# A change to a kernel

A Trainium2 kernel in raw Bass. Each change is traced through the code before it is run; then its result is given, and at the end why.

## The inputs

From the reference program:

~~~python
kernel_name = 'mk_seq_preln_d1_jaxref_r8_0c1830'
~~~

The reference program's inputs, by name, type and shape:

~~~text
L0_attn_x: float32 [8, 512, 128]
L0_attn_Wq: float32 [6, 128, 128]
L0_attn_Wk: float32 [6, 128, 128]
L0_attn_bq: float32 [6, 128]
L0_attn_bk: float32 [6, 128]
L0_attn_ln1_w: float32 [6, 128]
L0_attn_ln1_b: float32 [6, 128]
L0_attn_ln2_w: float32 [6, 128]
L0_attn_ln2_b: float32 [6, 128]
L0_attn_ln3_w: float32 [6, 128]
L0_attn_ln3_b: float32 [6, 128]
L0_attn_W1: float32 [6, 512, 128]
L0_attn_b1: float32 [6, 512]
L0_attn_W2: float32 [6, 128, 512]
L0_attn_b2: float32 [6, 128]
L0_ffn_w1_w: float32 [512, 128]
L0_ffn_w1_s: float32 [512]
L0_ffn_w2_w: float32 [512, 128]
L0_ffn_w2_s: float32 [512]
L0_ffn_h1_w: float32 [512, 512]
L0_ffn_h1_s: float32 [512]
L0_ffn_h2_w: float32 [512, 512]
L0_ffn_h2_s: float32 [512]
L0_ffn_w3_w: float32 [128, 512]
L0_ffn_w3_s: float32 [128]
~~~

## The kernel

This version passes the check below. Parts that the changes do not touch are left out, as marked.

~~~python
import concourse.bass as bass
from concourse import mybir
from contextlib import ExitStack
D, B, S, E, H, F = 6, 8, 512, 128, 16, 512
DH = E // H
P = 128
NT = S // P
NG = 4
HG = H // NG
QS = P // HG
NQ = NT * NG
TILES = NQ * 4
U = D * B
CH = F // P
EPS = 1e-5
NS = 5
ET = 16
LOADS = 3 + 3 * HG
C_B1, C_B2, C_W2, C_BB2, C_W3, C_BB3 = 0, 4, 5, 6, 7, 8
NCOL = 9
def build(nc, x, wqk, bqk, w1t, w2t, cols, rows, fw1, fw2, fh1, fh2, fw3, fcols, frow, gmat, sel, ident, out):
# ... lines 22 to 24 left out
    with ctx:
        def sb(name, shape, dt=f32):
            return ctx.enter_context(nc.sbuf_tensor(name, shape, dt))
        def sem(name):
            return ctx.enter_context(nc.semaphore(name))
        qk_dram = nc.dram_tensor("qk_split", [B, 4, P, S], f32, kind="Internal").ap()
        y_dram = nc.dram_tensor("y_kept", [B, P, NT, E], f32, kind="Internal").ap()
        hc = [sb(f"hc{i}", [P, NT, E + 1]) for i in range(2)]
        hs = sb("hs", [P, B, NT, E])
# ... lines 34 to 36 left out
        zinv = sb("zinv", [P, ET])
        rw = sb("rw", [P, ET, QS])
        ew = sb("ew", [P, 2, S])
        pt = sb("pt", [P, 2, NT, P])
        g_sb = sb("g_sb", [P, NT, NT, P])
        sel_sb = sb("sel_sb", [P, QS])
        id_sb = sb("id_sb", [P, P])
        z2inv = sb("z2inv", [P, NT])
        turn = sb("turn", [P, 1])
        one = sb("one", [P, 1])
        res = sb("res", [P, NT, E])
# ... lines 48 to 52 left out
        xh1 = sb("xh1", [P, NT, E])
        aff = sb("aff", [P, NT, E])
        xh2 = sb("xh2", [P, NT, E])
        h2t = sb("h2t", [P, S])
        h2r = sb("h2r", [P, S])
        relu = sb("relu", [P, CH, S])
        xh3 = sb("xh3", [P, NT, E])
        h3 = sb("h3", [P, NT, E])
        qf = sb("qf", [P, S])
        kf = sb("kf", [P, S])
        qhi, qlo = sb("qhi", [P, S], f32r), sb("qlo", [P, S], f32r)
        khi, klo = sb("khi", [P, S], f32r), sb("klo", [P, S], f32r)
        xin = [sb(f"xin{i}", [P, NT, E]) for i in range(2)]
        wqk_sb = sb("wqk_sb", [P, 2, E])
        bqk_sb = sb("bqk_sb", [P, 2])
        w1_sb = sb("w1_sb", [P, F])
        w2_sb = sb("w2_sb", [P, CH, E])
        col = sb("col", [P, NCOL])
        row = sb("row", [P, 4, E])
# ... lines 72 to 78 left out
        hid = [sb(f"hid{i}", [P, CH, S]) for i in range(2)]
        hid2 = [sb(f"hid_b{i}", [P, CH, S]) for i in range(2)]
        fh1_sb, fh2_sb = sb("fh1_sb", [P, CH, F]), sb("fh2_sb", [P, CH, F])
        fw1_sb, fw2_sb = sb("fw1_sb", [P, F]), sb("fw2_sb", [P, F])
        fw3_sb = sb("fw3_sb", [P, CH, E])
        fcol = sb("fcol", [P, 4, CH])
        frow_sb = sb("frow_sb", [P, E])
        y_sb = [sb(f"y{i}", [P, NT, E]) for i in range(2)]
        sc = [ctx.enter_context(nc.psum_tensor(f"sc{i}", [P, S], f32)) for i in range(NS)]
# ... lines 88 to 100 stand in the diff
        kept = sem("kept")
        scores_ready = sem("scores_ready")
        max_ready = sem("max_ready")
        exp_ready = sem("exp_ready")
        zinv_ready = sem("zinv_ready")
        weights_ready = sem("weights_ready")
# ... lines 107 to 111 left out
        z2_ready = sem("z2_ready")
        res_ready = sem("res_ready")
        bn_ready = [sem(f"bn_ready{i}") for i in range(4)]
# ... lines 115 to 117 left out
        xh_ready = [sem(f"xh_ready{i}") for i in range(4)]
        h1a_ready, h1_ready = sem("h1a_ready"), sem("h1_ready")
        xh2t_ready = sem("xh2t_ready")
        h2t_ready, h2r_ready = sem("h2t_ready"), sem("h2r_ready")
        up_ready, relu_ready = sem("up_ready"), sem("relu_ready")
        down_ready = sem("down_ready")
        h3a_ready, h3_ready = sem("h3a_ready"), sem("h3_ready")
        xh3t_ready, ht_ready = sem("xh3t_ready"), sem("ht_ready")
        q_ready, k_ready = sem("q_ready"), sem("k_ready")
        qf_ready, kf_ready = sem("qf_ready"), sem("kf_ready")
        qhi_ready, khi_ready = sem("qhi_ready"), sem("khi_ready")
        split_ready = sem("split_ready")
        y_ready = sem("y_ready")
# ... lines 131 to 136 left out
        def bank_user(j):
            if j >= NS:
                return j - NS
            last = [n for n in range(TILES) if n % NS == j][-1]
            return last - TILES
        def permuted(q):
            return q[:, :].rearrange("p (k i n) -> p i n k", i=NT, n=4)
        def by_tile(q):
            return q[:, :].rearrange("p (i n k) -> p i n k", i=NT, n=4)
# ... lines 146 to 151 stand in the diff
            sp.dma_start(wqk_sb[:, :, :], wqk[0]).then_inc(qkw_loaded, 16)
            sp.dma_start(bqk_sb[:, :], bqk[0]).then_inc(qkw_loaded, 16)
            sp.dma_start(id_sb[:, :], ident).then_inc(const_loaded, 16)
            sp.dma_start(g_sb[:, :, :, :], gmat).then_inc(const_loaded, 16)
            sp.dma_start(sel_sb[:, :], sel).then_inc(const_loaded, 16)
            def load_x(b, n, par):
                sp.dma_start(xin[par][:, :, :], x[bass.ds(b, 1), :, :, :].rearrange("a p t e -> p (a t) e")) \
                    .then_inc(x_loaded[par], 16)
            def store_split(b):
                for n, part in enumerate((qhi, qlo, khi, klo)):
                    sp.dma_start(qk_dram[bass.ds(b, 1), n, :, :].rearrange("a p s -> (a p) s"),
                                 part[:, :].bitcast(f32)).then_inc(kept, 16)
            def load_split(b, par):
# ... lines 165 to 175 left out
            def load_tokens(b, par):
                sp.dma_start(hc[par][:, :, 0:E], hs[:, bass.ds(b, 1), :, :].rearrange("p a t e -> p (a t) e")) \
                    .then_inc(hc_loaded[par], 16)
            for b in range(2):
                load_x(b, 0, b)
            def first_pair(v):
                for par in range(2):
# ... lines 183 to 185 left out
                    sp.wait_ge(split_ready, b * 2 + 2)
                    store_split(b)
            first_pair(0)
            with sp.Fori(1, B // 2) as v:
                first_pair(v)
            sp.wait_ge(kept, 64 * B)
            sp.wait_ge(filled, 4)
            sp.wait_ge(h3_ready, B)
# ... lines 194 to 246 stand in the diff
            sp.wait_ge(kept, 64 * U + 16 * B)
            load_y(0, 0)
            load_y(1, 1)
            def net_pair(v):
                for par in range(2):
                    b = v * 2 + par
                    sp.wait_ge(g_done, b + 1)
                    sp.dma_start(out[bass.ds(b, 1), :, :, :].rearrange("a p t e -> p (a t) e"), y_sb[par][:, :, :]) \
# ... lines 255 to 263 left out
        def _(gp):
# ... lines 265 to 271 left out
            def power(k, n):
                gp.wait_ge(veps_ready[k], n)
                nc.gpsimd.tensor_tensor(rstd[:, k, :], veps[:, k, :], nhalf[:, :], ALU.pow).then_inc(rstd_ready[k], 1)
            def low_part(full, high, low, full_ready, high_ready, n):
                gp.wait_ge(full_ready, n)
                nc.gpsimd.tensor_tensor(high[:, :], full[:, :], one[:, 0:1].to_broadcast([P, S]), ALU.mult) \
                    .then_inc(high_ready, 1)
                gp.wait_ge(high_ready, n)
                nc.gpsimd.tensor_tensor(low[:, :], full[:, :], high[:, :].bitcast(f32), ALU.subtract) \
                    .then_inc(split_ready, 1)
            def first_pair(v):
                for par in range(2):
                    b = v * 2 + par
                    power(3, b + 1)
                    gp.wait_ge(xh_ready[3], b + 1)
                    nc.gpsimd.tensor_copy(hs[:, bass.ds(b, 1), :, :].rearrange("p a t e -> p (a t e)"),
                                          xh3[:, :, :].rearrange("p t e -> p (t e)")).then_inc(h3_ready, 1)
# ... lines 289 to 337 stand in the diff
                dve.wait_ge(full_ready, n)
                nc.vector.tensor_copy(high[:, :], full[:, :]).then_inc(high_ready, 1)
                dve.wait_ge(high_ready, n)
                nc.vector.tensor_tensor(low[:, :], full[:, :], high[:, :].bitcast(f32), ALU.subtract) \
                    .then_inc(split_ready, 1)
            def stats(src, k, i, src_ready, n, last):
                dve.wait_ge(src_ready, n)
                ins = nc.vector.bn_stats(bn[:, k, i, :], src)
                if last:
                    ins.then_inc(bn_ready[k], 1)
            def spread(k, n):
                for i in range(NT):
                    ins = nc.vector.bn_aggr(mv[:, k, i, :], bn[:, k, i, :])
                ins.then_inc(mv_ready[k], 1)
                dve.wait_ge(mv_ready[k], n)
                nc.vector.tensor_scalar(veps[:, k, :], mv[:, k, :, 1], EPS, None, ALU.add).then_inc(veps_ready[k], 1)
            def apply(dst, src, k, n):
                dve.wait_ge(rstd_ready[k], n)
                for i in range(NT):
                    ins = nc.vector.tensor_scalar(dst[:, i, :], src(i), mv[:, k, i, 0:1], rstd[:, k, i:i + 1],
                                                  ALU.subtract, ALU.mult)
                ins.then_inc(xh_ready[k], 1)
# ... lines 360 to 379 left out
            with dve.Fori(1, B // 2) as v:
                first_pair(v)
            def score_max(t, j):
                dve.wait_ge(scores_ready, t * TILES + j + 1)
                nc.vector.tensor_reduce(negmax[:, j % ET:j % ET + 1], sc[j % NS][:, :], AX, ALU.max, negate=True) \
                    .then_inc(max_ready, 1)
            def invert_sums(t, q):
# ... lines 387 to 432 stand in the diff
                            residual(n, i, pn)
                        if on and j == at + 2:
                            stats(res[:, i, :], 0, i, res_ready, n * NT + i + 1, i == NT - 1)
# ... lines 436 to 490 stand in the diff
                    b = v * 2 + par
                    for c in range(CH):
                        dve.wait_ge(g_silu, b * CH + c + 1)
                        nc.vector.scalar_tensor_tensor(hid[par][:, c, :], banks[4 + c % 2][:, :], fcol[:, 1, c:c + 1],
                                                       gate[par][:, c, :], ALU.mult, ALU.mult).then_inc(g_hid, 1)
# ... lines 496 to 509 left out
        def _(act):
# ... lines 511 to 522 left out
            def exp_scores(t, j):
                act.wait_ge(max_ready, t * TILES + j + 1)
                if j % 4 == 0 and (type(t) is not int or t > 0 or j >= ET):
                    act.wait_ge(summed, t * NQ + j // 4 - 3)
                c = j % ET
                nc.scalar.activation(ex[:, c, :], sc[j % NS][:, :], ACT.Exp, bias=negmax[:, c:c + 1],
                                     accum_out=zsum[:, c:c + 1]).then_inc(exp_ready, 1)
            def exp_mean(t, i):
                act.wait_ge(summed, t * NQ + 4 * i + 4)
# ... lines 532 to 541 stand in the diff
                    if j == 6 and tail:
# ... lines 543 to 570 stand in the diff
                    b = v * 2 + par
                    for c in range(CH):
                        act.wait_ge(g_mm, b * 2 * CH + 2 * c + 2)
                        wait_later(act, g_done, v * 2)
                        nc.scalar.activation(gate[par][:, c, :], banks[2 + c % 2][:, :], ACT.Silu,
                                             scale=fcol[:, 0, c:c + 1]).then_inc(g_silu, 1)
                for k, product, dst in ((2, g_a, hid2), (3, g_b, hid)):
                    for par in range(2):
                        b = v * 2 + par
                        for c in range(CH):
                            act.wait_ge(product, b * CH + c + 1)
                            nc.scalar.activation(dst[par][:, c, :], banks[c % 2][:, :], ACT.Gelu,
                                                 scale=fcol[:, k, c:c + 1]).then_inc(g_gelu, 1)
# ... lines 584 to 587 left out
        def _(pe):
# ... lines 589 to 605 left out
            def score_tile(t, j, par):
                q, n = j // 4, j % 4
                i, g = q // NG, q % NG
                free = bank_user(j)
                if type(t) is not int or t > 0 or free >= 0:
                    pe.wait_ge(exp_ready, t * TILES + free + 1)
                flat = qb[par][:, g, :, :].rearrange("r h s -> r (h s)")
                nc.tensor.matmul(sc[j % NS][:, :], flat[:, NT * i + n::S // QS], kb[par][:, g, :], start=True, stop=True) \
                    .then_inc(scores_ready, 1)
            def sum_heads(t, q):
                pe.wait_ge(weights_ready, t * NQ + q + 1)
                i, g = q // NG, q % NG
                if g == 0 and (type(t) is not int or t > 0 or i > 0):
                    pe.wait_ge(ew_ready, t * NT + i)
                for n in range(4):
                    c = (4 * q + n) % ET
                    ins = nc.tensor.matmul(mean[n * QS:(n + 1) * QS, :], rw[:, c, :], ex[:, c, :],
                                           start=(g == 0), stop=(g == NG - 1))
                ins.then_inc(summed, 1)
            def transpose_mean(t, i):
                pe.wait_ge(ew_ready, t * NT + i + 1)
                for c in range(NT):
                    ins = nc.tensor.transpose(m0[:, c * P:c * P + P], ew[:, i % 2, c * P:c * P + P], id_sb[:, :])
                ins.then_inc(ewt_ready, 1)
            def attend(t, i, par, loaded):
# ... lines 631 to 737 stand in the diff
            def net_pair(v):
                for par in range(2):
                    b = v * 2 + par
                    yt = hs[:, bass.ds(b, 1), :, :].rearrange("p a t e -> p (a t e)")
                    for c in range(CH):
                        wait_later(pe, g_hid, v * (2 * CH) + max(par * CH + c - 1, 0))
# ... lines 744 to 783 left out
    wqk = np.stack([a["attn_Wq"].transpose(0, 2, 1), a["attn_Wk"].transpose(0, 2, 1)], axis=2)
    bqk = np.stack([a["attn_bq"], a["attn_bk"]], axis=2)
# ... lines 786 to 788 left out
    rows = np.stack([a["attn_ln1_w"], a["attn_ln1_b"], a["attn_ln3_w"], a["attn_ln3_b"]], axis=1)
# ... lines 790 to 811 left out
~~~

## The check

Each version is built for the chip and then run in the instruction-level simulator with its race detector on. The run must end, and the outputs must be finite and agree with the reference within bounds. A version can fail by a data race, a semaphore race, a deadlock, NaN or inf, wrong values, a read of memory that it has not written, or a refusal by the build. The simulator fills memory that was never written with NaN and refuses most reads of bytes that still belong to an earlier tile. The race detector takes semaphore waits and drains, with what follows from them, as order. Queue order serves between TensorE's matmuls and transposes, except in the row-tile case below; on another engine it does not order a compute instruction's write after an earlier compute instruction's read, whatever the distance. It also counts as data races, when nothing orders them, two engines on one PSUM bank and 32-partition quadrant, reads included; two matmuls from different row tiles of one tiling mode into one bank and quadrant; and two Pool instructions in which different Q7 cores both read or both write the same 16 partitions, the cores being counted from each operand's start partition. A wait on an engine's compute instruction covers its earlier compute instructions. Most reads of SBUF or PSUM bytes last written under another tensor's name are refused, padding included.

## Change 1, to the kernel above

~~~diff
--- before.py
+++ after.py
@@ -88,13 +88,15 @@
         mean = ctx.enter_context(nc.psum_tensor("mean", [P, S], f32))
         m0 = ctx.enter_context(nc.psum_tensor("m0", [P, S], f32))
         m1 = ctx.enter_context(nc.psum_tensor("m1", [P, S], f32))
-        sa_bank = [m1, m0, m1, m1]
+        up_bank = [m1, m1, m1, m0]
         banks = [*sc, mean, m0, m1]
         const_loaded = sem("const_loaded")
         qkw_loaded = sem("qkw_loaded")
         filled = sem("filled")
         x_loaded = [sem(f"x_loaded{i}") for i in range(2)]
+        row_loaded = sem("row_loaded")
         layer_loaded = sem("layer_loaded")
+        next_loaded = sem("next_loaded")
         net_loaded = sem("net_loaded")
         qk_loaded = [sem(f"qk_loaded{i}") for i in range(2)]
         hc_loaded = [sem(f"hc_loaded{i}") for i in range(2)]
@@ -146,6 +148,22 @@
         def wait_later(engine, what, count):
             if type(count) is not int or count > 0:
                 engine.wait_ge(what, count)
+        def turns(fori, body):
+            body(-1, 1, -1, scores=True, tail=False, late=None)
+            body(0, 0, 0, scores=True, tail=True, late=None)
+            body(1, 1, 0, scores=True, tail=True, late="inner")
+            with fori(1, (U - B) // 2) as v:
+                for par in range(2):
+                    body(v * 2 + par, par, v, scores=True, tail=True, late="inner")
+            v = (U - B) // 2
+            body(U - B, 0, v, scores=True, tail=True, late="inner")
+            body(U - B + 1, 1, v, scores=True, tail=True, late="last")
+            with fori(v + 1, U // 2 - 1) as v:
+                for par in range(2):
+                    body(v * 2 + par, par, v, scores=True, tail=True, late="last")
+            body(U - 2, 0, U // 2 - 1, scores=True, tail=True, late="last")
+            body(U - 1, 1, U // 2 - 1, scores=False, tail=True, late="last")
+            body(U, 0, U // 2, scores=False, tail=False, late="last")
         block = ctx.enter_context(nc.Block())
         @block.sync
         def _(sp):
@@ -194,53 +212,72 @@
             for t in range(2):
                 load_split(t, t)
                 load_tokens(t, t)
-            def load_layer(n, project):
-                sp.wait_ge(kf_ready, n * B + B)
-                sp.wait_ge(qf_ready, n * B + B)
-                sp.wait_ge(h3_ready, n * B + B)
+            def load_layer(n, first):
                 one = bass.ds(n, 1)
+                if not first:
+                    sp.wait_ge(h3_ready, n * B + B)
+                sp.dma_start(row[:, :, :], rows[one, :, :].to_broadcast([P, 4, E])).then_inc(row_loaded, 16)
+                if not first:
+                    sp.wait_ge(down_ready, n * B)
+                    sp.wait_ge(ht_ready, n * B + B)
                 sp.dma_start(w1_sb[:, :], w1t[one, :, :].rearrange("a p f -> p (a f)")).then_inc(layer_loaded, 16)
                 sp.dma_start(w2_sb[:, :, :], w2t[one, :, :, :].rearrange("a p c e -> p (a c) e")).then_inc(layer_loaded, 16)
                 sp.dma_start(col[:, :], cols[one, :, :].rearrange("a p c -> p (a c)")).then_inc(layer_loaded, 16)
-                sp.dma_start(row[:, :, :], rows[one, :, :].to_broadcast([P, 4, E])).then_inc(layer_loaded, 16)
-                if project:
-                    nxt = bass.ds(n + 1, 1)
-                    sp.dma_start(wqk_sb[:, :, :], wqk[nxt, :, :, :].rearrange("a p c e -> p (a c) e")).then_inc(layer_loaded, 16)
-                    sp.dma_start(bqk_sb[:, :], bqk[nxt, :, :].rearrange("a p c -> p (a c)")).then_inc(layer_loaded, 16)
-            def body(u, par, project, load):
-                if load:
-                    sp.wait_ge(scores_ready, u * TILES + TILES)
-                    load_split((u + 2) % B, par)
-                    sp.wait_ge(res_ready, u * NT + NT)
-                    load_tokens((u + 2) % B, par)
-                if project:
-                    sp.wait_ge(split_ready, u * 2 + 2 * B + 2)
-                    store_split(u % B)
-                else:
-                    sp.wait_ge(y_ready, u - (U - B) + 1)
-                    sp.dma_start(y_dram[bass.ds(u % B, 1), :, :, :].rearrange("a p t e -> p (a t) e"), h3[:, :, :]) \
-                        .then_inc(kept, 16)
-            with sp.Fori(0, D - 1) as n:
-                load_layer(n, True)
-                with sp.Fori(0, B // 2) as v:
-                    for par in range(2):
-                        body(n * B + v * 2 + par, par, True, True)
-            load_layer(D - 1, False)
-            sp.wait_ge(kept, U * 64)
+            def load_next(n):
+                sp.wait_ge(kf_ready, n * B + B)
+                sp.wait_ge(qf_ready, n * B + B)
+                nxt = bass.ds(n + 1, 1)
+                sp.dma_start(wqk_sb[:, :, :], wqk[nxt, :, :, :].rearrange("a p c e -> p (a c) e")).then_inc(next_loaded, 16)
+                sp.dma_start(bqk_sb[:, :], bqk[nxt, :, :].rearrange("a p c -> p (a c)")).then_inc(next_loaded, 16)
             def load_x_again(u, par):
                 sp.dma_start(xin[par][:, :, :], x[bass.ds(u % B, 1), :, :, :].rearrange("a p t e -> p (a t) e")) \
                     .then_inc(x_loaded[par], 16)
-            with sp.Fori(0, B // 2 - 1) as v:
-                for par in range(2):
-                    u = v * 2 + (U - B) + par
-                    body(u, par, False, True)
-                    load_x_again(u + 2, par)
-            body(U - 2, 0, False, False)
+            def body(u, par, late, layer=None, more=True, again=True):
+                w = u - 1
+                if more:
+                    sp.wait_ge(scores_ready, u * TILES + TILES)
+                    load_split((u + 2) % B, par)
+                if layer is not None:
+                    load_layer(layer, late is None)
+                if more:
+                    sp.wait_ge(res_ready, u * NT + NT)
+                    load_tokens((u + 2) % B, par)
+                if late == "inner":
+                    sp.wait_ge(split_ready, w * 2 + 2 * B + 2)
+                    store_split(w % B)
+                if late == "last":
+                    sp.wait_ge(y_ready, w - (U - B) + 1)
+                    sp.dma_start(y_dram[bass.ds(w % B, 1), :, :, :].rearrange("a p t e -> p (a t) e"), h3[:, :, :]) \
+                        .then_inc(kept, 16)
+                    if again:
+                        load_x_again(w + 2, 1 - par)
+            load_layer(0, True)
+            load_next(0)
+            body(0, 0, None)
+            body(1, 1, "inner")
+            with sp.Fori(1, B // 2) as v:
+                for par in range(2):
+                    body(v * 2 + par, par, "inner")
+            with sp.Fori(1, D - 1) as n:
+                body(n * B, 0, "inner", layer=n)
+                load_next(n)
+                body(n * B + 1, 1, "inner")
+                with sp.Fori(1, B // 2) as v:
+                    for par in range(2):
+                        body(n * B + v * 2 + par, par, "inner")
+            body(U - B, 0, "inner", layer=D - 1)
+            sp.wait_ge(kept, U * 64)
+            body(U - B + 1, 1, "last")
+            with sp.Fori(1, B // 2 - 1) as v:
+                for par in range(2):
+                    body(v * 2 + (U - B) + par, par, "last")
             sp.wait_ge(scores_ready, U * TILES)
             for dst, src in ((fw1_sb[:, :], fw1), (fw2_sb[:, :], fw2), (fh1_sb[:, :, :], fh1), (fh2_sb[:, :, :], fh2),
                              (fw3_sb[:, :, :], fw3), (fcol[:, :, :], fcols), (frow_sb[:, :], frow.to_broadcast([P, E]))):
                 sp.dma_start(dst, src).then_inc(net_loaded, 16)
-            body(U - 1, 1, False, False)
+            body(U - 2, 0, "last", more=False)
+            body(U - 1, 1, "last", more=False, again=False)
+            body(U, 0, "last", more=False, again=False)
             def load_y(b, par):
                 sp.dma_start(y_sb[par][:, :, :], y_dram[bass.ds(b, 1), :, :, :].rearrange("a p t e -> p (a t) e")) \
                     .then_inc(y_loaded[par], 16)
@@ -289,49 +326,100 @@
             first_pair(0)
             with gp.Fori(1, B // 2) as v:
                 first_pair(v)
-            def body(u, project):
-                gp.wait_ge(layer_loaded, (u // B) * 96 + (96 if project else 64))
-                power(0, u + 1)
-                gp.wait_ge(xh_ready[0], u + 1)
-                nc.gpsimd.tensor_tensor(aff[:, :, :], xh1[:, :, :], row[:, 0:1, :].to_broadcast([P, NT, E]), ALU.mult) \
-                    .then_inc(h1a_ready, 1)
-                gp.wait_ge(h1a_ready, u + 1)
-                nc.gpsimd.tensor_tensor(aff[:, :, :], aff[:, :, :], row[:, 1:2, :].to_broadcast([P, NT, E]), ALU.add) \
-                    .then_inc(h1_ready, 1)
-                power(1, u + 1)
-                gp.wait_ge(h2t_ready, u + 1)
-                nc.gpsimd.tensor_tensor(h2r[:, :], h2t[:, :], col[:, C_B2:C_B2 + 1].to_broadcast([P, S]), ALU.add) \
-                    .then_inc(h2r_ready, 1)
-                power(2, u + 1)
-                gp.wait_ge(xh_ready[2], u + 1)
-                nc.gpsimd.tensor_tensor(aff[:, :, :], xh3[:, :, :], row[:, 2:3, :].to_broadcast([P, NT, E]), ALU.mult) \
-                    .then_inc(h3a_ready, 1)
-                gp.wait_ge(h3a_ready, u + 1)
-                if project:
-                    nc.gpsimd.tensor_tensor(hs[:, bass.ds(u % B, 1), :, :].rearrange("p a t e -> p (a t) e"),
+            def row_weights(t, q):
+                gp.wait_ge(zinv_ready, t * NQ + q + 1)
+                c = 4 * q % ET
+                nc.gpsimd.tensor_tensor(rw[:, c:c + 4, :],
+                                        sel_sb[:, :].rearrange("p (a q) -> p a q", a=1).to_broadcast([P, 4, QS]),
+                                        zinv[:, c:c + 4].rearrange("p (a q) -> p a q", q=1).to_broadcast([P, 4, QS]),
+                                        ALU.mult).then_inc(weights_ready, 1)
+            def high_part(full, high, full_ready, high_ready, n):
+                gp.wait_ge(full_ready, n)
+                nc.gpsimd.tensor_tensor(high[:, :], full[:, :], one[:, 0:1].to_broadcast([P, S]), ALU.mult) \
+                    .then_inc(high_ready, 1)
+            def low_part(full, high, low, high_ready, n):
+                gp.wait_ge(high_ready, n)
+                nc.gpsimd.tensor_tensor(low[:, :], full[:, :], high[:, :].bitcast(f32), ALU.subtract) \
+                    .then_inc(split_ready, 1)
+            gp.wait_ge(const_loaded, 48)
+            def body(u, par, v, scores, tail, late):
+                t, w = u + 1, u - 1
+                y = w - (U - B)
+                inner, last = late == "inner", late == "last"
+                if late:
+                    power(2, w + 1)
+                if tail:
+                    row_weights(u, NQ - 1)
+                if scores:
+                    row_weights(t, 0)
+                    row_weights(t, 1)
+                if late:
+                    gp.wait_ge(xh_ready[2], w + 1)
+                    nc.gpsimd.tensor_tensor(aff[:, :, :], xh3[:, :, :], row[:, 2:3, :].to_broadcast([P, NT, E]), ALU.mult) \
+                        .then_inc(h3a_ready, 1)
+                if scores:
+                    row_weights(t, 2)
+                if inner:
+                    gp.wait_ge(h3a_ready, w + 1)
+                    nc.gpsimd.tensor_tensor(hs[:, bass.ds(w % B, 1), :, :].rearrange("p a t e -> p (a t) e"),
                                             aff[:, :, :], row[:, 3:4, :].to_broadcast([P, NT, E]), ALU.add) \
                         .then_inc(h3_ready, 1)
-                    gp.wait_ge(kept, u * 64 + 64 * B)
-                    low_part(qf, qhi, qlo, qf_ready, qhi_ready, u + B + 1)
-                    low_part(kf, khi, klo, kf_ready, khi_ready, u + B + 1)
-            def last_body(u, par):
-                body(u, False)
-                n = u - (U - B)
-                nc.gpsimd.tensor_tensor(aff[:, :, :], aff[:, :, :], row[:, 3:4, :].to_broadcast([P, NT, E]), ALU.add) \
-                    .then_inc(h3_ready, 1)
-                gp.wait_ge(h3_ready, u + B + 1)
-                gp.wait_ge(x_loaded[par], (n // 2) * 16 + (B // 2 + 1) * 16)
-                gp.wait_ge(kept, n * 16 + 64 * U)
-                nc.gpsimd.tensor_tensor(h3[:, :, :], aff[:, :, :], xin[par][:, :, :], ALU.add).then_inc(y_ready, 1)
-                power(3, u - (U - B) + B + 1)
-            with gp.Fori(0, (U - B) // 2) as v:
-                for par in range(2):
-                    body(v * 2 + par, True)
-            with gp.Fori(0, B // 2 - 1) as v:
-                for par in range(2):
-                    last_body(v * 2 + (U - B) + par, par)
-            last_body(U - 2, 0)
-            last_body(U - 1, 1)
+                if last:
+                    gp.wait_ge(h3a_ready, w + 1)
+                    nc.gpsimd.tensor_tensor(aff[:, :, :], aff[:, :, :], row[:, 3:4, :].to_broadcast([P, NT, E]), ALU.add) \
+                        .then_inc(h3_ready, 1)
+                    gp.wait_ge(h3_ready, w + B + 1)
+                    gp.wait_ge(x_loaded[1 - par], (y // 2) * 16 + (B // 2 + 1) * 16)
+                    wait_later(gp, kept, y * 16 + 64 * U)
+                    nc.gpsimd.tensor_tensor(h3[:, :, :], aff[:, :, :], xin[1 - par][:, :, :], ALU.add).then_inc(y_ready, 1)
+                if scores:
+                    row_weights(t, 3)
+                if tail:
+                    gp.wait_ge(row_loaded, (u // B) * 16 + 16)
+                    power(0, u + 1)
+                if scores:
+                    row_weights(t, 4)
+                if tail:
+                    gp.wait_ge(xh_ready[0], u + 1)
+                    nc.gpsimd.tensor_tensor(aff[:, :, :], xh1[:, :, :], row[:, 0:1, :].to_broadcast([P, NT, E]), ALU.mult) \
+                        .then_inc(h1a_ready, 1)
+                if scores:
+                    row_weights(t, 5)
+                if tail:
+                    gp.wait_ge(h1a_ready, u + 1)
+                    nc.gpsimd.tensor_tensor(aff[:, :, :], aff[:, :, :], row[:, 1:2, :].to_broadcast([P, NT, E]), ALU.add) \
+                        .then_inc(h1_ready, 1)
+                if last:
+                    power(3, y + B + 1)
+                if scores:
+                    row_weights(t, 6)
+                if tail:
+                    power(1, u + 1)
+                if scores:
+                    row_weights(t, 7)
+                if inner:
+                    gp.wait_ge(kept, w * 64 + 64 * B)
+                    high_part(qf, qhi, qf_ready, qhi_ready, w + B + 1)
+                    low_part(qf, qhi, qlo, qhi_ready, w + B + 1)
+                if scores:
+                    row_weights(t, 8)
+                if tail:
+                    gp.wait_ge(layer_loaded, (u // B) * 48 + 48)
+                    gp.wait_ge(h2t_ready, u + 1)
+                    nc.gpsimd.tensor_tensor(h2r[:, :], h2t[:, :], col[:, C_B2:C_B2 + 1].to_broadcast([P, S]), ALU.add) \
+                        .then_inc(h2r_ready, 1)
+                if scores:
+                    row_weights(t, 9)
+                if inner:
+                    high_part(kf, khi, kf_ready, khi_ready, w + B + 1)
+                if scores:
+                    row_weights(t, 10)
+                if inner:
+                    low_part(kf, khi, klo, khi_ready, w + B + 1)
+                if scores:
+                    for q in range(11, NQ - 1):
+                        row_weights(t, q)
+            turns(gp.Fori, body)
         @block.vector
         def _(dve):
             def split(full, high, low, full_ready, high_ready, n):
@@ -387,46 +475,38 @@
                 dve.wait_ge(exp_ready, t * TILES + 4 * q + 4)
                 c = 4 * q % ET
                 nc.vector.reciprocal(zinv[:, c:c + 4], zsum[:, c:c + 4]).then_inc(zinv_ready, 1)
-            def row_weights(t, q):
-                dve.wait_ge(zinv_ready, t * NQ + q + 1)
-                c = 4 * q % ET
-                nc.vector.tensor_tensor(rw[:, c:c + 4, :],
-                                        sel_sb[:, :].rearrange("p (a q) -> p a q", a=1).to_broadcast([P, 4, QS]),
-                                        zinv[:, c:c + 4].rearrange("p (a q) -> p a q", q=1).to_broadcast([P, 4, QS]),
-                                        ALU.mult).then_inc(weights_ready, 1)
             def relative(t, i):
                 dve.wait_ge(ewt_ready, t * NT + i + 1)
                 nc.vector.tensor_tensor(pt[:, i % 2, :, :], m0[:, :].rearrange("p (c l) -> p c l", c=NT),
                                         g_sb[:, i, :, :], ALU.mult).then_inc(pt_ready, 1)
             def invert_row(t, i):
                 dve.wait_ge(sa_ready, t * NT + i + 1)
-                nc.vector.reciprocal(z2inv[:, i:i + 1], sa_bank[i][:, E:E + 1]).then_inc(z2_ready, 1)
+                nc.vector.reciprocal(z2inv[:, i:i + 1], m0[:, E:E + 1]).then_inc(z2_ready, 1)
             def residual(t, i, par):
                 dve.wait_ge(z2_ready, t * NT + i + 1)
-                nc.vector.scalar_tensor_tensor(res[:, i, :], sa_bank[i][:, 0:E], z2inv[:, i:i + 1],
+                nc.vector.scalar_tensor_tensor(res[:, i, :], m0[:, 0:E], z2inv[:, i:i + 1],
                                                hc[par][:, i, 0:E], ALU.mult, ALU.add).then_inc(res_ready, 1)
-            def body(u, par, tail, scores, project):
-                t, tp = u + 1, 1 - par
-                if tail:
-                    dve.wait_ge(layer_loaded, (u // B) * 96 + (96 if project else 64))
+            def body(u, par, v, scores, tail, late):
+                t, tp, w = u + 1, 1 - par, u - 1
+                y = w - (U - B) + B
+                inner, last = late == "inner", late == "last"
                 for j in range(TILES):
-                    for k, at in ((0, 19), (1, 28), (2, 49), (3, 58)):
-                        if tail and j == at and k < 3:
-                            dve.wait_ge(bn_ready[k], u + 1)
-                        if tail and j == at and k == 3 and not project:
-                            dve.wait_ge(bn_ready[3], u - (U - B) + B + 1)
+                    if tail and j == 20:
+                        dve.wait_ge(bn_ready[0], u + 1)
+                    if tail and j == 31:
+                        dve.wait_ge(bn_ready[1], u + 1)
+                    if late and j == 11:
+                        dve.wait_ge(bn_ready[2], w + 1)
+                    if last and j == 22:
+                        dve.wait_ge(bn_ready[3], y + 1)
                     if scores:
                         score_max(t, j)
                     if j == 1 and tail:
                         invert_sums(u, NQ - 1)
-                    if j == 2 and tail:
-                        row_weights(u, NQ - 1)
                     if j % 4 == 1 and j > 4 and scores:
                         invert_sums(t, j // 4 - 1)
-                    if j % 4 == 2 and j > 4 and scores:
-                        row_weights(t, j // 4 - 1)
-                    for i, at, n, on, pn in ((2, 0, u, tail, par), (3, 16, u, tail, par),
-                                             (0, 32, t, scores, tp), (1, 52, t, scores, tp)):
+                    for i, at, n, on, pn in ((2, 1, u, tail, par), (3, 17, u, tail, par),
+                                             (0, 33, t, scores, tp), (1, 49, t, scores, tp)):
                         if on and j == at:
                             invert_row(n, i)
                         if on and j == at + 1:
@@ -436,55 +516,36 @@
                     for i, at, n, on in ((3, 12, u, tail), (0, 28, t, scores), (1, 44, t, scores), (2, 60, t, scores)):
                         if on and j == at:
                             relative(n, i)
-                    if not tail:
-                        continue
-                    if j == 19:
+                    if late and j == 10:
+                        for i in range(NT):
+                            stats(m1[:, i * E:i * E + E], 2, i, down_ready, w + 1, i == NT - 1)
+                    if late and j == 11:
+                        spread(2, w + 1)
+                    if late and j == 14:
+                        apply(xh3, lambda i: m1[:, i * E:i * E + E], 2, w + 1)
+                    if tail and j == 20:
                         spread(0, u + 1)
-                    if j == 22:
+                    if last and j == 21:
+                        for i in range(NT):
+                            stats(h3[:, i, :], 3, i, y_ready, y - B + 1, i == NT - 1)
+                    if last and j == 22:
+                        spread(3, y + 1)
+                    if tail and j == 23:
                         apply(xh1, lambda i: res[:, i, :], 0, u + 1)
-                    if j == 27:
+                    if inner and j == 24:
+                        dve.wait_ge(q_ready, w + B + 1)
+                        nc.vector.tensor_scalar(permuted(qf), by_tile(m1), bqk_sb[:, 0:1], DH ** -0.5, ALU.add, ALU.mult) \
+                            .then_inc(qf_ready, 1)
+                    if tail and j == 30:
                         for i in range(NT):
                             stats(aff[:, i, :], 1, i, h1_ready, u + 1, i == NT - 1)
-                    if j == 28:
+                    if tail and j == 31:
                         spread(1, u + 1)
-                    if j == 31:
+                    if last and j == 32:
+                        apply(xh3, lambda i: h3[:, i, :], 3, y + 1)
+                    if tail and j == 34:
                         apply(xh2, lambda i: aff[:, i, :], 1, u + 1)
-                    if j == 35:
-                        dve.wait_ge(xh2t_ready, u + 1)
-                        nc.vector.tensor_scalar(h2t[:, :], m0[:, :], col[:, C_W2:C_W2 + 1], col[:, C_BB2:C_BB2 + 1],
-                                                ALU.mult, ALU.add).then_inc(h2t_ready, 1)
-                    if j == 48:
-                        for i in range(NT):
-                            stats(m1[:, i * E:i * E + E], 2, i, down_ready, u + 1, i == NT - 1)
-                    if j == 49:
-                        spread(2, u + 1)
-                    if j == 51:
-                        apply(xh3, lambda i: m1[:, i * E:i * E + E], 2, u + 1)
-                    if project and j == 58:
-                        dve.wait_ge(xh3t_ready, u + B + 1)
-                        nc.vector.tensor_scalar(h2t[:, :], m0[:, :], col[:, C_W3:C_W3 + 1], col[:, C_BB3:C_BB3 + 1],
-                                                ALU.mult, ALU.add).then_inc(ht_ready, 1)
-                    if project and j == 62:
-                        dve.wait_ge(q_ready, u + B + 1)
-                        nc.vector.tensor_scalar(permuted(qf), by_tile(m1), bqk_sb[:, 0:1], DH ** -0.5, ALU.add, ALU.mult) \
-                            .then_inc(qf_ready, 1)
-                    if not project and j == 57:
-                        n = u - (U - B) + B + 1
-                        for i in range(NT):
-                            stats(h3[:, i, :], 3, i, y_ready, n - B, i == NT - 1)
-                    if not project and j == 58:
-                        spread(3, u - (U - B) + B + 1)
-                    if not project and j == 61:
-                        apply(xh3, lambda i: h3[:, i, :], 3, u - (U - B) + B + 1)
-            body(-1, 1, False, True, True)
-            with dve.Fori(0, (U - B) // 2) as v:
-                for par in range(2):
-                    body(v * 2 + par, par, True, True, True)
-            with dve.Fori((U - B) // 2, U // 2 - 1) as v:
-                for par in range(2):
-                    body(v * 2 + par, par, True, True, False)
-            body(U - 2, 0, True, True, False)
-            body(U - 1, 1, True, False, False)
+            turns(dve.Fori, body)
             dve.wait_ge(net_loaded, 7 * 16)
             def net_pair(v):
                 for par in range(2):
@@ -532,10 +593,12 @@
                 if type(t) is not int or t > 0 or i >= 2:
                     act.wait_ge(ewt_ready, t * NT + i - 1)
                 nc.scalar.activation(ew[:, i % 2, :], mean[:, :], ACT.Exp).then_inc(ew_ready, 1)
-            def body(u, par, tail, scores, project):
-                t = u + 1
-                if tail:
-                    act.wait_ge(layer_loaded, (u // B) * 96 + (96 if project else 64))
+            def affine(src, k, done):
+                nc.scalar.activation(h2t[:, :], src[:, :], ACT.Identity, scale=col[:, k:k + 1], bias=col[:, k + 1:k + 2]) \
+                    .then_inc(done, 1)
+            def body(u, par, v, scores, tail, late):
+                t, w = u + 1, u - 1
+                inner, last = late == "inner", late == "last"
                 for j in range(TILES):
                     if scores:
                         exp_scores(t, j)
@@ -543,28 +606,27 @@
                         exp_mean(u, 3)
                     if j in (22, 38, 54) and scores:
                         exp_mean(t, j // 16 - 1)
-                    for c, at in ((0, 36), (1, 37), (2, 40), (3, 41)):
+                    if inner and j == 17:
+                        act.wait_ge(xh3t_ready, w + B + 1)
+                        affine(m1, C_W3, ht_ready)
+                    if inner and j == 24:
+                        act.wait_ge(k_ready, w + B + 1)
+                        act.wait_ge(split_ready, w * 2 + 2 * B)
+                        nc.scalar.activation(kf[:, :], m0[:, :], ACT.Identity, bias=bqk_sb[:, 1:2]).then_inc(kf_ready, 1)
+                    if last and j == 36:
+                        act.wait_ge(xh3t_ready, w - (U - B) + U + 1)
+                        nc.scalar.activation(hs[:, bass.ds(w % B, 1), :, :].rearrange("p a t e -> p (a t e)"), m1[:, :],
+                                             ACT.Copy).then_inc(ht_ready, 1)
+                    if tail and j == 39:
+                        act.wait_ge(layer_loaded, (u // B) * 48 + 48)
+                        act.wait_ge(xh2t_ready, u + 1)
+                        affine(m1, C_W2, h2t_ready)
+                    for c, at in ((0, 44), (1, 48), (2, 52), (3, 55)):
                         if tail and j == at:
                             act.wait_ge(up_ready, u * CH + c + 1)
-                            nc.scalar.activation(relu[:, c, :], (m1 if c % 2 == 0 else m0)[:, :], ACT.Relu,
+                            nc.scalar.activation(relu[:, c, :], up_bank[c][:, :], ACT.Relu,
                                                  bias=col[:, C_B1 + c:C_B1 + c + 1]).then_inc(relu_ready, 1)
-                if tail and project:
-                    act.wait_ge(k_ready, u + B + 1)
-                    act.wait_ge(split_ready, u * 2 + 2 * B)
-                    nc.scalar.activation(kf[:, :], m0[:, :], ACT.Identity, bias=bqk_sb[:, 1:2]).then_inc(kf_ready, 1)
-                if tail and not project:
-                    act.wait_ge(xh3t_ready, u - (U - B) + U + 1)
-                    nc.scalar.activation(hs[:, bass.ds(u % B, 1), :, :].rearrange("p a t e -> p (a t e)"), m0[:, :],
-                                         ACT.Copy).then_inc(ht_ready, 1)
-            body(-1, 1, False, True, True)
-            with act.Fori(0, (U - B) // 2) as v:
-                for par in range(2):
-                    body(v * 2 + par, par, True, True, True)
-            with act.Fori((U - B) // 2, U // 2 - 1) as v:
-                for par in range(2):
-                    body(v * 2 + par, par, True, True, False)
-            body(U - 2, 0, True, True, False)
-            body(U - 1, 1, True, False, False)
+            turns(act.Fori, body)
             act.wait_ge(net_loaded, 7 * 16)
             def net_pair(v):
                 for par in range(2):
@@ -631,107 +693,99 @@
                 pe.wait_ge(hc_loaded[par], loaded)
                 pe.wait_ge(pt_ready, t * NT + i + 1)
                 for c in range(NT):
-                    ins = nc.tensor.matmul(sa_bank[i][:, 0:E + 1], pt[:, i % 2, c, :], hc[par][:, c, :],
+                    ins = nc.tensor.matmul(m0[:, 0:E + 1], pt[:, i % 2, c, :], hc[par][:, c, :],
                                            start=(c == 0), stop=(c == NT - 1))
                 ins.then_inc(sa_ready, 1)
-            def up(u, c):
-                nc.tensor.matmul((m1 if c % 2 == 0 else m0)[:, :], w1_sb[:, c * P:c * P + P], h2t[:, :],
-                                 start=True, stop=True).then_inc(up_ready, 1)
-            def down(i):
+            def transpose_tokens(src, done):
+                for i in range(NT):
+                    ins = nc.tensor.transpose(m1[:, i * P:i * P + P], src[:, i, :], id_sb[:, :])
+                ins.then_inc(done, 1)
+            def up(c):
+                nc.tensor.matmul(up_bank[c][:, :], w1_sb[:, c * P:c * P + P], h2t[:, :], start=True, stop=True) \
+                    .then_inc(up_ready, 1)
+            def down(i, done):
                 dst = m1[:, i * E:i * E + E]
                 nc.tensor.matmul(dst, h2r[:, i * P:i * P + P], id_sb[:, :], start=True, stop=False)
                 for c in range(CH):
                     ins = nc.tensor.matmul(dst, relu[:, c, i * P:i * P + P], w2_sb[:, c, :], start=False, stop=(c == CH - 1))
-                return ins
-            def body(u, par, pair, tail, scores, project):
-                t, tp = u + 1, 1 - par
-                tpair = pair + par if tail else 0
-                if tail:
-                    pe.wait_ge(layer_loaded, (u // B) * 96 + (96 if project else 64))
-                for s in range(NQ):
+                if done is not None:
+                    ins.then_inc(done, 1)
+            def body(u, par, v, scores, tail, late):
+                t, tp, w = u + 1, 1 - par, u - 1
+                tv = v + par
+                inner, last = late == "inner", late == "last"
+                for j in range(TILES):
                     if scores:
-                        if s == 0:
-                            pe.wait_ge(qk_loaded[tp], tpair * (16 * LOADS) + 16 * LOADS)
-                        for n in range(4):
-                            score_tile(t, 4 * s + n, tp)
-                    if s < 2 and tail:
-                        sum_heads(u, NQ - 2 + s)
-                    if s >= 2 and scores:
-                        sum_heads(t, s - 2)
-                    if s == 2 and tail:
+                        if j == 0:
+                            pe.wait_ge(qk_loaded[tp], tv * (16 * LOADS) + 16 * LOADS)
+                        score_tile(t, j, tp)
+                    if j in (0, 4, 8) and tail:
+                        sum_heads(u, j // 4 + 13)
+                    if scores and j % 4 == 0 and j >= 16 and j % 16 != 12:
+                        sum_heads(t, j // 4 - 3)
+                    if scores and j % 16 == 14:
+                        sum_heads(t, j // 4 - 3)
+                    if j == 13 and tail:
+                        pe.wait_ge(res_ready, u * NT + 3)
                         transpose_mean(u, 3)
-                    if s == 3 and tail:
-                        pe.wait_ge(res_ready, u * NT + 3)
-                        attend(u, 3, par, pair * 16 + 16)
-                    if s in (6, 10, 14) and scores:
-                        i = s // 4 - 1
-                        if tail and i == 1:
+                    if j in (29, 45, 61) and scores:
+                        i = j // 16 - 1
+                        if i == 0 and inner:
+                            pe.wait_ge(kf_ready, w + B + 1)
+                        if i == 2 and tail:
                             pe.wait_ge(relu_ready, u * CH + 4)
-                        if tail and i == 2 and project:
-                            pe.wait_ge(ht_ready, u + B + 1)
-                        if i == 2 and not (tail and project):
+                        if type(t) is not int or t * NT + i > 0:
+                            pe.wait_ge(res_ready, t * NT + i)
+                        transpose_mean(t, i)
+                    if j == 2 and tail:
+                        attend(u, 2, par, v * 16 + 16)
+                    if j == 18 and tail:
+                        attend(u, 3, par, v * 16 + 16)
+                    if j in (34, 50) and scores:
+                        attend(t, j // 16 - 2, tp, tv * 16 + 16)
+                    if late and j in (3, 6, 10):
+                        down({3: 1, 6: 2, 10: 3}[j], down_ready if j == 10 else None)
+                    if inner and j == 19:
+                        pe.wait_ge(xh_ready[2], w + 1)
+                        transpose_tokens(xh3, xh3t_ready)
+                    if inner and j == 25:
+                        pe.wait_ge(ht_ready, w + B + 1)
+                        pe.wait_ge(next_loaded, (w // B) * 32 + 32)
+                        nc.tensor.matmul(m1[:, :], wqk_sb[:, 0, :], h2t[:, :], start=True, stop=True).then_inc(q_ready, 1)
+                    if inner and j == 26:
+                        pe.wait_ge(res_ready, u * NT + 4)
+                        nc.tensor.matmul(m0[:, :], wqk_sb[:, 1, :], h2t[:, :], start=True, stop=True).then_inc(k_ready, 1)
+                    if last and j == 37:
+                        pe.wait_ge(xh_ready[3], w - (U - B) + B + 1)
+                        transpose_tokens(xh3, xh3t_ready)
+                    if tail and j == 41:
+                        if inner:
+                            pe.wait_ge(qf_ready, w + B + 1)
+                        if last:
+                            pe.wait_ge(ht_ready, w + B + 1)
+                        pe.wait_ge(xh_ready[1], u + 1)
+                        transpose_tokens(xh2, xh2t_ready)
+                    if tail and j == 47:
+                        pe.wait_ge(layer_loaded, (u // B) * 48 + 48)
+                        pe.wait_ge(h2t_ready, u + 1)
+                        up(0)
+                    if tail and j == 51:
+                        pe.wait_ge(relu_ready, u * CH + 1)
+                        up(1)
+                    if tail and j == 55:
+                        pe.wait_ge(relu_ready, u * CH + 2)
+                        up(2)
+                    if tail and j == 57:
+                        if scores:
                             pe.wait_ge(res_ready, t * NT + 2)
-                        transpose_mean(t, i)
-                    if s in (7, 12) and scores:
-                        i = 0 if s == 7 else 1
-                        if i == 0 and tail:
-                            pe.wait_ge(res_ready, t * NT)
-                        attend(t, i, tp, tpair * 16 + 16)
-                    if s == 7 and tail:
-                        pe.wait_ge(xh_ready[1], u + 1)
-                        for i in range(NT):
-                            ins = nc.tensor.transpose(m0[:, i * P:i * P + P], xh2[:, i, :], id_sb[:, :])
-                        ins.then_inc(xh2t_ready, 1)
-                    if s == 8 and tail:
-                        pe.wait_ge(h2t_ready, u + 1)
-                        if scores:
-                            pe.wait_ge(res_ready, t * NT + 1)
-                        up(u, 0)
-                        up(u, 1)
-                    if s == 9 and tail:
-                        pe.wait_ge(relu_ready, u * CH + 1)
-                        up(u, 2)
-                        pe.wait_ge(relu_ready, u * CH + 2)
-                        up(u, 3)
-                    if s == 10 and tail:
+                        else:
+                            pe.wait_ge(res_ready, u * NT + 4)
+                        up(3)
+                    if tail and j == 63:
                         pe.wait_ge(relu_ready, u * CH + 4)
                         pe.wait_ge(h2r_ready, u + 1)
-                        down(0)
-                        down(1)
-                    if s == 11 and tail:
-                        down(2)
-                        down(3).then_inc(down_ready, 1)
-                    if s == 13 and tail and project:
-                        pe.wait_ge(xh_ready[2], u + 1)
-                        if scores:
-                            pe.wait_ge(res_ready, t * NT + 2)
-                        for i in range(NT):
-                            ins = nc.tensor.transpose(m0[:, i * P:i * P + P], xh3[:, i, :], id_sb[:, :])
-                        ins.then_inc(xh3t_ready, 1)
-                    if s == 14 and tail and project:
-                        nc.tensor.matmul(m1[:, :], wqk_sb[:, 0, :], h2t[:, :], start=True, stop=True).then_inc(q_ready, 1)
-                    if s == 15 and scores:
-                        if tail and project:
-                            pe.wait_ge(qf_ready, u + B + 1)
-                        elif tail:
-                            pe.wait_ge(xh_ready[2], u + 1)
-                        attend(t, 2, tp, tpair * 16 + 16)
-                    if s == 15 and tail and project:
-                        nc.tensor.matmul(m0[:, :], wqk_sb[:, 1, :], h2t[:, :], start=True, stop=True).then_inc(k_ready, 1)
-                    if s == 15 and tail and not project:
-                        pe.wait_ge(xh_ready[3], u - (U - B) + B + 1)
-                        for i in range(NT):
-                            ins = nc.tensor.transpose(m0[:, i * P:i * P + P], xh3[:, i, :], id_sb[:, :])
-                        ins.then_inc(xh3t_ready, 1)
-            body(-1, 1, -1, False, True, True)
-            with pe.Fori(0, (U - B) // 2) as v:
-                for par in range(2):
-                    body(v * 2 + par, par, v, True, True, True)
-            with pe.Fori((U - B) // 2, U // 2 - 1) as v:
-                for par in range(2):
-                    body(v * 2 + par, par, v, True, True, False)
-            body(U - 2, 0, U // 2 - 1, True, True, False)
-            body(U - 1, 1, U // 2 - 1, True, False, False)
+                        down(0, None)
+            turns(pe.Fori, body)
             pe.wait_ge(net_loaded, 7 * 16)
             pe.wait_ge(ht_ready, U + B)
             pe.wait_ge(res_ready, U * NT)
~~~

### Trace

1. Hunks in order.
 - PSUM names: `sa_bank` goes, and `up_bank = [m1, m1, m1, m0]` comes. New semaphores `row_loaded` and `next_loaded`.
 - `turns`: a shared schedule of bodies for u = -1..U, with U=48, B=8.
 - sync: `load_layer` is split into row, w1/w2/col and `load_next`; the stores now trail by one sequence (w=u-1).
 - gpsimd: takes `row_weights` over from vector; splits become `high_part`/`low_part`; LN3 affine work is one turn late.
 - vector: `m0` serves all attends; LN3 stats, q and y stats move to the next turn; the h2t writes leave.
 - scalar: writes h2t from m1 through `affine`, and kf from m0; `hs` from m1 in the last layer.
 - tensor: per-j schedule; up, attend and the token transposes are re-banked.

2. Turn coverage. `turns` runs -1, 0, 1, then v=1..19 (u=2..39), then U-B=40 ("inner", w=39), 41 ("last", w=40), v=21..22 (u=42..45), 46, 47, 48. In the last Fori the bounds are `v + 1`, where `v` is rebound by the `with` only after the call evaluates 21. Each compute engine meets w=0..39 as inner and 40..47 as last. Sync: 0, 1, 2..7, layers 1..4 (8..39), 40, 41, 42..45, 46, 47, 48. These agree.

3. Semaphore totals. Each layer gives 48 on `layer_loaded`, waited as (u//B)*48+48. Row gives 16 per layer; next gives 32, waited as (w//B)*32+32. With w=39 that is 160, and `load_next` ran for n=0..4, which is 160. Can a later increment meet an earlier wait? Layer n+1's loads follow `down_ready >= n*B` and `ht_ready >= n*B+B`, after all previous waiters. `row` follows `h3_ready`, after the last gpsimd reader.

4. Does `load_next(n)` overwrite wqk while it is read? It waits kf and qf for n*B+B, hence all projections of the previous layer. At n=1, body(8) has late work w=7; kf for w=7 is number 16, and n*B+B=16. Fine. The PE wait for w=7 is 32. For w=8 it is 64, after `load_next(1)`.

5. Does sync block itself at body(8)? Order: `scores_ready` for turn 8 scores (made in turn 7), `load_split`, then `load_layer(1)` waits h3_ready 16 (w=7, gpsimd in turn 8), then `down_ready` 8 (w=7, turn 8 j=10) and `ht_ready` 16 (turn 8 j=17). Turn 8 before j=17 needs `qk_loaded` for t=9, loaded in sync body(7), and tokens for t=8, in body(6). Gpsimd h3 for w=7 needs down of w=7 and `row_weights` for early scores. No circle. Then `load_tokens(10)` needs res_ready 36 (u=8's attend 3, j=18). `store_split(7)` needs split_ready for w=7 at turn 8. Fine. `load_tokens(u+2)` reads hs slot (u+2)%B; h3 for that slot in the preceding layer is w=u+2-8, long done; sync order: h3_ready waited at n*B+B covers only the previous layer. For u=6: sequence 8, slot 0, needs h3 of w=0. Before it `store_split(w)` at body(5) waited split_ready for w=4, and Pool's instruction order places h3 of w=4 earlier, so w=0 is covered.

6. `load_split((u+2)%B)` reads qk_dram of sequence u+2-8, stored by sync earlier. What orders DRAM read after write? For u=6, slot 0 stored in body(1). The wait `gp.wait_ge(kept, w*64+64*B)` for w=4 demands the stores of w≤3; sync waits `split_ready` for w=4 in body(5), which follows gpsimd's kept wait. So slot 0 landed. At u=7 likewise.

7. Gpsimd against vector: zinv and rw slots. `invert_sums(t,q+4)` overwrites zinv columns that `row_weights(t,q)` read. Vector's zinv write for q+4 waits exp_ready of 4(q+4)+4. exp_scores at j multiple of 4 waits `summed` j//4-3, which follows weights_ready q. So ordered. rw overwritten by q+4 is read by sum_heads q; the zinv wait implies summed q+1. Closed.

8. PE schedule of sums. sum_heads(t, j//4-3): j=16→1, 20→2, 24→3, 32→5, 36→6, 40→7, 48→9, 52→10, 56→11; j%16==14: j=14→0, since 14//4=3; 30→4; 46→8; 62→12. Order 0,1,2,3,4,... holds. Tail j=0,4,8→13,14,15. Exact. exp_scores at j=16 waits summed t*16+1, given after score tile 14 and weights 0. Score tile 16 on PE follows sum 0 at j=14, whose weights need zinv 0: vector `invert_sums(t,0)` at j=5. Good. At j=20 ACT wants summed 2, from PE j=16: needs weights 1, zinv at vector j=9. Weights for q=3 at PE j=24 needs zinv 3 at vector j=17, needing exp 16. PE runs ahead up to tile 24 through bank waits on exp. Fine.
 Gpsimd order: at q=2 it needs LN3 `xh_ready[2]`, vector j=14, needing down_ready at PE j=10 and power(2). PE j=10 needs tile 10 and exp of tile 5, no weights of t; but sum_heads(u,15) at j=8 needs row_weights(u,15), zinv at vector j=1, and gpsimd's power(2,w+1) comes before it. power(2) needs veps[2], set by spread(2) at vector j=11, which needs stats j=10 → down_ready at PE j=10 → in-order after sum_heads(u,15) at PE j=8 → weights 15 → gpsimd `row_weights(u, NQ-1)` → after `power(2, w+1)`. This is a closed loop if the order in gpsimd's body is as printed.

9. Recheck of step 8. Gpsimd: `if late: power(2, w + 1)` then `if tail: row_weights(u, NQ - 1)`. `power` begins `gp.wait_ge(veps_ready[k], n)`. veps[2] number w+1 is incremented only in `spread(2, w + 1)` at vector j==11. That spread waits bn_ready[2], from stats at j==10, waiting `down_ready, w + 1`. That increment is only in `down(3, down_ready)` at PE j==10. On PE at j==8 comes `sum_heads(u, 8 // 4 + 13)` = sum_heads(u,15), opening with `pe.wait_ge(weights_ready, u*NQ + 16)`. Does another path raise weights_ready? Gpsimd's previous turn issues `row_weights(t, q)` for q = 0..7, 8, 9, 10, then `range(11, NQ - 1)`, that is 11..14: fifteen of them. The sixteenth is the tail one. So for u=1, weights_ready reaches 31 before turn 1 and sum_heads(1,15) needs 32.

10. Is the first late turn u=1? There tail=True and late="inner", so power(2,1) comes first. Turn 0 has late=None and passes. Could down for w=0 come earlier? Turn 0's j=63 issues only down(0, None). So PE halts at j=8 of turn 1, gpsimd at its first line, vector at j=10. No unseen line increments these inside `turns`, unless an omitted definition does; the printed `power` and `sum_heads` are complete.

11. Other places, briefly. `h2t` by scalar: written at j=17 and j=39, and h2r's Pool read before j=39 falls inside the chain to down. m0 in turn 0 alternates transpose, relative, attend through res_ready waits. ACT Identity with column scale and bias is legal.

12. Forecast: a cycle, certain on every schedule in turn 1: PE waits weights, gpsimd waits veps, vector waits down, down stands behind PE's wait. Any race elsewhere would need what runs before the halt to expose it, and none was found there.

Verdict before the run: it deadlocks (chance of passing: 4 in 100).

### Result

The version deadlocked.

~~~text
DeadlockException: Deadlock detected!
simulate(): machine quiescent with 55 timeline(s) still parked — deadlock:
  core 0 I-1247: parked on SemWait { wait: SyncWait { sync_type: semaphore, id: 136, ant_name: Some("veps_ready2"), wait_mode: sem_ge_imm, wait_value: Some(1), wait_reg: None }, receive_overhead_ns: 35 }
  core 0 I-232: parked on SemWait { wait: SyncWait { sync_type: semaphore, id: 125, ant_name: Some("res_ready"), wait_mode: sem_ge_imm, wait_value: Some(8), wait_reg: None }, receive_overhead_ns: 0 }
  core 0 I-2579: parked on SemWait { wait: SyncWait { sync_type: semaphore, id: 114, ant_name: Some("scores_ready"), wait_mode: sem_ge_imm, wait_value: Some(138), wait_reg: None }, receive_overhead_ns: 7 }
[cut]
~~~

## Trying a fix

Steps 8 to 10 found it. `veps_ready2` 1 is `power(2, w + 1)` at u=1; `scores_ready` 138 is vector's `score_max(2, 9)`, so vector stops at j=9, not step 10's j=10; `res_ready` 8 is sync's body(1). The list is cut. Issue the sixteenth weights before that power.

~~~diff
--- before.py
+++ after.py
@@ -347,8 +347,8 @@
                 y = w - (U - B)
                 inner, last = late == "inner", late == "last"
+                if tail:
+                    row_weights(u, NQ - 1)
                 if late:
                     power(2, w + 1)
-                if tail:
-                    row_weights(u, NQ - 1)
                 if scores:
                     row_weights(t, 0)
~~~

`row_weights(u, NQ - 1)` needs only vector's j=1, so `sum_heads(u, 15)` can run, `down` ends at j=10 and `spread(2, w + 1)` frees the power. `row_weights(t, 0)` then follows vector's j=11 and is first needed at PE j=14. No count or tile changes. The late turns have not run yet, so a race in the re-banked m0 and m1 could still appear; the waits recounted there hold. Chance of passing: 82 in 100.

The patched version passed the check.

The pass confirms that the cycle is gone and that no second fault shows in the later turns under this check; the patched version was not run on a chip. The swap cures the fault and adds no wait or count. TensorE's own wait, `weights_ready` 32, is not among the printed messages; it is read from the code, and the passing run agrees with it.

## Why change 1 failed

The rule comes from the code: each engine runs its stream in order, and `wait_ge` holds it until the count arrives. Before the change vector issued `row_weights(u, NQ - 1)` itself at j=2, so no wait of gpsimd's for a variance could stand ahead of it.

A chip would hang too: the Trainium skill's page on debugging hangs names unsatisfiable semaphore waits as a cause.

The trace in hindsight. The trace's forecast was right, by the real cause. Steps 8 and 9 decided it: `power` before `row_weights(u, NQ - 1)`, and the recount of 31 against 32 on `weights_ready` holds.

Step 10 is false in "vector at j=10", as the first try says: tile 9 lies behind TensorE's blocked sum. Step 12's "vector waits down" is false for the same reason: vector waits on `scores_ready`. The down link is a second missing condition further along, so the cycle stands without it.

In step 5, "No circle" holds for sync's own waits only. The chain it names, from h3 of w=7 to down of w=7, passes through `sum_heads(8, 15)` and `power(2, 8)`, which is the loop of step 8. In step 3, "Layer n+1's loads" should be layer n's by the code's numbering, since `load_layer(n)` holds those waits; the order drawn there stands.

Step 11 misplaces a read. Pool's `h2r` read waits `h2t_ready` for u+1, which the j=39 write raises, so it comes after that write. The overwrite it must precede is in the next turn, at j=17 if that turn is inner and at j=39 if it is last, and the chain through `h2r_ready` and down orders both.

The result settles that no omitted line raised `veps_ready[2]` before that wait. It shows nothing about later turns of the failing version; the patched version's run covers those, where the trace named no second fault.

To carry over. When work is moved to a later turn or to another engine's queue, take each wait in that queue and check that what raises it does not need, through any engine, an increment that stands behind the wait.
